# Expert phase of a routed FFN: per-tile gather semaphores, split evacuation of the transposed rows, and earlier splitting of the first W2

A Trainium2 kernel in raw Bass, reviewed for correctness before it was run.

## The reference

~~~python
import numpy as np
import jax
import jax.numpy as jnp
def _softmax(x, axis=-1):
    return jax.nn.softmax(x, axis=axis)
def _gelu(x):
    return jax.nn.gelu(x, approximate=True)
def _silu(x):
    return jax.nn.silu(x)
def _sigmoid(x):
    return jax.nn.sigmoid(x)
def _layernorm(x, axis=-1, eps=1e-05):
    m = jnp.mean(x, axis=axis, keepdims=True)
    v = jnp.var(x, axis=axis, keepdims=True)
    return (x - m) / jnp.sqrt(v + eps)
def _scatter_add(tgt, idx, src, axis=0):
    return tgt.at[idx].add(src)
def _segment_sum(src, seg, n):
    return jax.ops.segment_sum(src, seg, n)
kernel_name = 'mk_vit_tower_d1_tok_img768_r4_cad461'
def setup_inputs(seed: int=0):
    np.random.seed(seed)
    _w = jnp.asarray
    def _rec_inputs():
        import jax
        import jax.numpy as jnp
        _rk = jax.random.key(seed)
        x = -0.00016672 + 0.999947 * jax.random.normal(jax.random.fold_in(_rk, 1), (64, 3, 96, 96), jnp.float32)
        return x
    x = _rec_inputs()
    def _L0_tok_setup():
        import jax, jax.numpy as jnp
        import numpy as np
        B, C, H, W = (64, 3, 96, 96)
        P = 16
        NH, NW = (H // P, W // P)
        N = NH * NW
        PATCH_DIM = C * P * P
        DIM = 192
        def _layernorm(x, g, b, eps=1e-05):
            mu = jnp.mean(x, axis=-1, keepdims=True)
            var = jnp.var(x, axis=-1, keepdims=True)
            return (x - mu) * jax.lax.rsqrt(var + eps) * g + b
        key = jax.random.key(seed)
        ks = jax.random.split(key, 8)
        img = jax.random.normal(ks[0], (B, C, H, W), dtype=jnp.float32)
        ln1_g = jnp.ones((PATCH_DIM,), jnp.float32)
        ln1_b = jnp.zeros((PATCH_DIM,), jnp.float32)
        W_lin = jax.random.normal(ks[1], (PATCH_DIM, DIM), jnp.float32) / np.sqrt(PATCH_DIM)
        b_lin = jnp.zeros((DIM,), jnp.float32)
        ln2_g = jnp.ones((DIM,), jnp.float32)
        ln2_b = jnp.zeros((DIM,), jnp.float32)
        pos_embedding = jax.random.normal(ks[2], (1, N + 1, DIM), jnp.float32)
        cls_token = jax.random.normal(ks[3], (1, 1, DIM), jnp.float32)
        return {'img': img, 'ln1_g': ln1_g, 'ln1_b': ln1_b, 'W_lin': W_lin, 'b_lin': b_lin, 'ln2_g': ln2_g, 'ln2_b': ln2_b, 'pos_embedding': pos_embedding, 'cls_token': cls_token}
    _L0_tok_all = _L0_tok_setup()
    _L0_tok_in = {k: v for k, v in _L0_tok_all.items() if k in ('ln1_g', 'ln1_b', 'W_lin', 'b_lin', 'ln2_g', 'ln2_b', 'pos_embedding', 'cls_token')}
    del _L0_tok_all
    def _L0_attn_setup():
        import jax, jax.numpy as jnp
        import numpy as np
        B, T, D = (2, 512, 192)
        H, K, V = (8, 64, 96)
        F = 32
        def positional_features(positions, feature_size, seq_length):
            nb = feature_size // 2
            pow_rate = np.exp(np.log(seq_length + 1) / nb).astype(np.float32)
            center_widths = pow_rate ** jnp.arange(1, nb + 1, dtype=jnp.float32) - 1.0
            emb = (center_widths[None, :] > jnp.abs(positions)[:, None]).astype(jnp.float32)
            return jnp.concatenate([emb, jnp.sign(positions)[:, None] * emb], axis=-1)
        def relative_shift(x):
            b, h, t1, t2 = x.shape
            x = jnp.pad(x, ((0, 0), (0, 0), (0, 0), (1, 0)))
            x = x.reshape(b, h, t2 + 1, t1)[:, :, 1:, :].reshape(b, h, t1, t2)
            return x[..., :(t2 + 1) // 2]
        key = jax.random.key(seed)
        ks = jax.random.split(key, 9)
        w = lambda k, shape: jax.random.normal(k, shape, jnp.float32) * 0.02
        return {'x': jax.random.normal(ks[0], (B, T, D), jnp.float32), 'Wq': w(ks[1], (D, H * K)), 'Wk': w(ks[2], (D, H * K)), 'Wv': w(ks[3], (D, H * V)), 'Wrk': w(ks[4], (F, H * K)), 'r_w_bias': w(ks[5], (H, K)), 'r_r_bias': w(ks[6], (H, K)), 'Wo': w(ks[7], (H * V, D)), 'bo': jnp.zeros((D,), jnp.float32)}
    _L0_attn_all = _L0_attn_setup()
    _L0_attn_in = {k: v for k, v in _L0_attn_all.items() if k in ('Wq', 'Wk', 'Wv', 'Wrk', 'r_w_bias', 'r_r_bias', 'Wo', 'bo')}
    del _L0_attn_all
    def _L0_ffn_setup():
        import jax, jax.numpy as jnp
        import numpy as np
        DIM = 192
        NUM_EXPERTS = 8
        TOP_K = 2
        MLP_RATIO = 4
        CAPACITY_RATIO = 1.25
        key = jax.random.key(seed)
        ks = jax.random.split(key, 6)
        B, N, C = (16, 256, DIM)
        H = MLP_RATIO * C
        s_in = 1.0 / np.sqrt(C)
        s_h = 1.0 / np.sqrt(H)
        return {'x': jax.random.normal(ks[0], (B, N, C), dtype=jnp.float32), 'Wg': jax.random.normal(ks[1], (C, NUM_EXPERTS), dtype=jnp.float32) * s_in, 'W1': jax.random.normal(ks[2], (NUM_EXPERTS, C, H), dtype=jnp.float32) * s_in, 'b1': jnp.zeros((NUM_EXPERTS, H), dtype=jnp.float32), 'W2': jax.random.normal(ks[3], (NUM_EXPERTS, H, C), dtype=jnp.float32) * s_h, 'b2': jnp.zeros((NUM_EXPERTS, C), dtype=jnp.float32)}
    _L0_ffn_all = _L0_ffn_setup()
    _L0_ffn_in = {k: v for k, v in _L0_ffn_all.items() if k in ('Wg', 'W1', 'b1', 'W2', 'b2')}
    del _L0_ffn_all
    return {'x': x, 'L0_tok_ln1_g': _L0_tok_in['ln1_g'], 'L0_tok_ln1_b': _L0_tok_in['ln1_b'], 'L0_tok_W_lin': _L0_tok_in['W_lin'], 'L0_tok_b_lin': _L0_tok_in['b_lin'], 'L0_tok_ln2_g': _L0_tok_in['ln2_g'], 'L0_tok_ln2_b': _L0_tok_in['ln2_b'], 'L0_tok_pos_embedding': _L0_tok_in['pos_embedding'], 'L0_tok_cls_token': _L0_tok_in['cls_token'], 'L0_attn_Wq': _L0_attn_in['Wq'], 'L0_attn_Wk': _L0_attn_in['Wk'], 'L0_attn_Wv': _L0_attn_in['Wv'], 'L0_attn_Wrk': _L0_attn_in['Wrk'], 'L0_attn_r_w_bias': _L0_attn_in['r_w_bias'], 'L0_attn_r_r_bias': _L0_attn_in['r_r_bias'], 'L0_attn_Wo': _L0_attn_in['Wo'], 'L0_attn_bo': _L0_attn_in['bo'], 'L0_ffn_Wg': _L0_ffn_in['Wg'], 'L0_ffn_W1': _L0_ffn_in['W1'], 'L0_ffn_b1': _L0_ffn_in['b1'], 'L0_ffn_W2': _L0_ffn_in['W2'], 'L0_ffn_b2': _L0_ffn_in['b2']}
def reference(x, L0_tok_ln1_g, L0_tok_ln1_b, L0_tok_W_lin, L0_tok_b_lin, L0_tok_ln2_g, L0_tok_ln2_b, L0_tok_pos_embedding, L0_tok_cls_token, L0_attn_Wq, L0_attn_Wk, L0_attn_Wv, L0_attn_Wrk, L0_attn_r_w_bias, L0_attn_r_r_bias, L0_attn_Wo, L0_attn_bo, L0_ffn_Wg, L0_ffn_W1, L0_ffn_b1, L0_ffn_W2, L0_ffn_b2):
    import jax
    import jax.numpy as jnp
    def _L0_tok_ref(img, ln1_g, ln1_b, W_lin, b_lin, ln2_g, ln2_b, pos_embedding, cls_token):
        import jax, jax.numpy as jnp
        import numpy as np
        B, C, H, W = (64, 3, 96, 96)
        P = 16
        NH, NW = (H // P, W // P)
        N = NH * NW
        PATCH_DIM = C * P * P
        DIM = 192
        def _layernorm(x, g, b, eps=1e-05):
            mu = jnp.mean(x, axis=-1, keepdims=True)
            var = jnp.var(x, axis=-1, keepdims=True)
            return (x - mu) * jax.lax.rsqrt(var + eps) * g + b
        b = img.shape[0]
        x = img.reshape(b, C, NH, P, NW, P)
        x = jnp.transpose(x, (0, 2, 4, 3, 5, 1))
        x = x.reshape(b, N, PATCH_DIM)
        x = _layernorm(x, ln1_g, ln1_b)
        x = jnp.einsum('bnp,pd->bnd', x, W_lin) + b_lin
        x = _layernorm(x, ln2_g, ln2_b)
        cls = jnp.broadcast_to(cls_token, (b, 1, DIM))
        x = jnp.concatenate([cls, x], axis=1)
        x = x + pos_embedding[:, :N + 1]
        return x
    def _L0_attn_ref(x, Wq, Wk, Wv, Wrk, r_w_bias, r_r_bias, Wo, bo):
        import jax, jax.numpy as jnp
        import numpy as np
        B, T, D = (2, 512, 192)
        H, K, V = (8, 64, 96)
        F = 32
        def positional_features(positions, feature_size, seq_length):
            nb = feature_size // 2
            pow_rate = np.exp(np.log(seq_length + 1) / nb).astype(np.float32)
            center_widths = pow_rate ** jnp.arange(1, nb + 1, dtype=jnp.float32) - 1.0
            emb = (center_widths[None, :] > jnp.abs(positions)[:, None]).astype(jnp.float32)
            return jnp.concatenate([emb, jnp.sign(positions)[:, None] * emb], axis=-1)
        def relative_shift(x):
            b, h, t1, t2 = x.shape
            x = jnp.pad(x, ((0, 0), (0, 0), (0, 0), (1, 0)))
            x = x.reshape(b, h, t2 + 1, t1)[:, :, 1:, :].reshape(b, h, t1, t2)
            return x[..., :(t2 + 1) // 2]
        b, t, _ = x.shape
        q = (x @ Wq).reshape(b, t, H, K).transpose(0, 2, 1, 3) * K ** (-0.5)
        k = (x @ Wk).reshape(b, t, H, K).transpose(0, 2, 1, 3)
        v = (x @ Wv).reshape(b, t, H, V).transpose(0, 2, 1, 3)
        content = jnp.einsum('bhtk,bhsk->bhts', q + r_w_bias[None, :, None, :], k)
        positions = jnp.arange(-t + 1, t, dtype=jnp.float32)
        pos_emb = positional_features(positions, F, t)
        r_k = (pos_emb @ Wrk).reshape(2 * t - 1, H, K)
        rel = jnp.einsum('bhtk,rhk->bhtr', q + r_r_bias[None, :, None, :], r_k)
        rel = relative_shift(rel)
        attn = jax.nn.softmax(content + rel, axis=-1)
        out = jnp.einsum('bhts,bhsv->bhtv', attn, v)
        out = out.transpose(0, 2, 1, 3).reshape(b, t, H * V)
        return out @ Wo + bo
    def _L0_ffn_ref(x, Wg, W1, b1, W2, b2):
        import jax, jax.numpy as jnp
        import numpy as np
        DIM = 192
        NUM_EXPERTS = 8
        TOP_K = 2
        MLP_RATIO = 4
        CAPACITY_RATIO = 1.25
        B, N, C = x.shape
        E = W1.shape[0]
        K = TOP_K
        T = B * N
        cap = int(CAPACITY_RATIO * T * K / E)
        xf = x.reshape(T, C)
        logits = xf @ Wg
        topv, topi = jax.lax.top_k(logits, K)
        w = jax.nn.softmax(topv, axis=-1)
        priority = w[:, 0]
        order = jnp.argsort(-priority)
        e_ids = topi[order].reshape(T * K)
        w_ord = w[order].reshape(T * K)
        tok_rep = jnp.repeat(order, K)
        oh = jax.nn.one_hot(e_ids, E, dtype=jnp.int32)
        pos = (jnp.cumsum(oh, axis=0) * oh).sum(-1) - 1
        keep = pos < cap
        slot = jnp.where(keep, e_ids * cap + pos, E * cap)
        buf = jnp.zeros((E * cap + 1, C), xf.dtype).at[slot].set(xf[tok_rep])
        buf_e = buf[:E * cap].reshape(E, cap, C)
        h = jax.nn.gelu(jnp.einsum('ecd,edh->ech', buf_e, W1) + b1[:, None, :], approximate=False)
        out = jnp.einsum('ech,ehd->ecd', h, W2) + b2[:, None, :]
        out_flat = jnp.concatenate([out.reshape(E * cap, C), jnp.zeros((1, C), xf.dtype)], axis=0)
        y_assign = out_flat[slot] * (w_ord * keep.astype(xf.dtype))[:, None]
        y = jnp.zeros((T, C), xf.dtype).at[tok_rep].add(y_assign)
        return y.reshape(B, N, C)
    h = _L0_tok_ref(x, L0_tok_ln1_g, L0_tok_ln1_b, L0_tok_W_lin, L0_tok_b_lin, L0_tok_ln2_g, L0_tok_ln2_b, L0_tok_pos_embedding, L0_tok_cls_token)
    h = h + _L0_attn_ref(_layernorm(h, axis=-1), L0_attn_Wq, L0_attn_Wk, L0_attn_Wv, L0_attn_Wrk, L0_attn_r_w_bias, L0_attn_r_r_bias, L0_attn_Wo, L0_attn_bo)
    h = h + _L0_ffn_ref(_layernorm(h, axis=-1), L0_ffn_Wg, L0_ffn_W1, L0_ffn_b1, L0_ffn_W2, L0_ffn_b2)
    return h
_drawn_inputs = setup_inputs
def setup_inputs(seed=0):
    import zlib
    import numpy as np
    out = dict(_drawn_inputs(seed))
    spreads = {'L0_tok_ln1_g': (1.0, 0.2),
     'L0_tok_ln1_b': (0.0, 0.1),
     'L0_tok_b_lin': (0.0, 0.1),
     'L0_tok_ln2_g': (1.0, 0.2),
     'L0_tok_ln2_b': (0.0, 0.1),
     'L0_attn_bo': (0.0, 0.1),
     'L0_ffn_b1': (0.0, 0.1),
     'L0_ffn_b2': (0.0, 0.1)}
    factors = {'L0_attn_Wq': 6.086,
     'L0_attn_Wk': 4.636,
     'L0_attn_Wrk': 8.0,
     'L0_attn_r_w_bias': 7.579,
     'L0_attn_r_r_bias': 8.0}
    for name, (base, spread) in spreads.items():
        noise = np.random.default_rng([zlib.crc32(name.encode()), seed]).standard_normal(out[name].shape)
        drawn = base * np.exp(spread * noise) if base else spread * noise
        out[name] = jnp.asarray(drawn.astype(out[name].dtype))
    for name, factor in factors.items():
        out[name] = (out[name] * factor).astype(out[name].dtype)
    return out
~~~

## The kernel before

This version passed the check below.

Parts that the change does not touch are left out, as marked.

~~~python
from contextlib import ExitStack
import numpy as np
import concourse.bass as bass
from concourse import mybir
F32 = mybir.dt.float32
BF16 = mybir.dt.bfloat16
FP16 = mybir.dt.float16
F32R = mybir.dt.float32r
I32 = mybir.dt.int32
ALU = mybir.AluOpType
ACT = mybir.ActivationFunctionType
AX = mybir.AxisListType
B, C, IMG, PATCH = 64, 3, 96, 16
NH = IMG // PATCH
D = 192
T = NH * NH + 1
H, K, V, F = 8, 64, 96, 32
R = 2 * T - 1
E, HID = 8, 4 * D
CAP = int(1.25 * B * T * 2 / E)
EPS = 1e-5
IPG = 3
G = IPG * T
NG = -(-B // IPG)
STEPS = NG // 2
ROWS = NG * G
LAST = B * T - (NG - 1) * G
G2 = 2 * G
KD = D // 2
HB = H // 2
WIDE = 640
SKEW = WIDE - 1
REL_IMG = T * SKEW
SPLIT = 96
PD = C * PATCH * PATCH
PC = PD // 128
XF = NH * PD
TAIL = 4
XW = D + TAIL
NT = -(-CAP // 128)
HALF = CAP // 2
HC = HID // 128
NQKV = 2 * H * K + H * V
HIGH_BY_DVE = (1, 3)
N_EARLY, N_CONST, N_QKV, N_AW = 5, 17, 12, 7
UNITS = NH * NH // 2
NF = NH // 2
WAYS, LEVELS = 16, 6
LEAST = -0.25 - 2.0 ** -24
HALF_ULP = 2.0 ** -25
BY_DVE = 12
BY_ACT = NG - BY_DVE
REPEATS = ((0, 6), (12, 17), (17, 22), (6, 12))
TURN = [g for a, z in REPEATS for g in range(a, z)]
FAR = 4096.0
FOLD = 1221
BIG = 1.0e6
# ... lines 58 to 60 left out
BLOCKS = ((0, 0), (0, 1), (0, 2), (1, 0), (1, 1))
def head_at(j):
    return j % HB * 2 + j // HB
def is_step(s, n):
    return isinstance(s, int) and s == n
def tile_rows(i):
    return min(128, CAP - 128 * i)
def build(nc, x, ln1_g, ln1_b, W_lin, b_lin, ln2_g, ln2_b, pos_embedding, cls_token,
          Wq, Wk, Wv, Wrk, r_w_bias, r_r_bias, Wo, bo, Wg, W1, b1, W2, b2,
          c_ident, c_block, c_ind, c_pos, c_iota, c_upper, c_real, c_tok, c_blank, out):
    h_dram = nc.dram_tensor("h_tokens", [ROWS, D], F32).ap()
    rel_dram = nc.dram_tensor("rel_scores", [NG * IPG * REL_IMG + WIDE], F32).ap()
    xr_dram = nc.dram_tensor("routed_rows", [ROWS, XW], F32).ap()
    sums = nc.dram_tensor("running_sums", [B * T + NT * 128, D], F32).ap()
    with ExitStack() as ctx:
        def sb(name, shape, dt=F32):
            return ctx.enter_context(nc.sbuf_tensor(name, shape, dt))
        phase = ctx.enter_context(ExitStack())
        def early(name, shape, dt=F32):
            return phase.enter_context(nc.sbuf_tensor(name, shape, dt))
        def sem(name):
            return ctx.enter_context(nc.semaphore(name))
        PS = ctx.enter_context(nc.psum_tensor("PS", [128, 8, 512], F32))
# ... lines 84 to 219 left out
        narrow = narrow_stage.enter_context(nc.sbuf_tensor("narrow", [128, 60 * D], F32))
# ... lines 221 to 338 left out
        s_dig = sem("digit_psum")
        s_thr = sem("threshold_ready")
        s_ab = sem("kept_classes_ready")
        s_pre = sem("kept_before_psum")
        s_inexp = sem("positions_in_expert_ready")
        s_dest = sem("second_dest_values_ready")
        s_hot = sem("slot_one_hots_ready")
        s_tab = sem("slot_table_psum")
        s_gid = sem("slot_table_ready")
        s_xs = sem("routed_rows_stored")
        s_b2w = sem("output_bias_weighted")
        s_xe0 = sem("expert_rows_cleared")
        s_ex0 = [sem(f"first_rows_gathered{n}") for n in range(NT)]
        s_ex = [sem(f"expert_rows_loaded{p}") for p in range(2)]
        s_eb = [sem(f"expert_biases_loaded{p}") for p in range(2)]
        s_w1r = sem("w1_loaded")
        s_w2r = sem("w2_loaded")
        s_w1h = sem("w1_high")
        s_w1l = sem("w1_low")
        s_w2h = sem("w2_high")
        s_w2l = sem("w2_low")
        s_xep = sem("xeT_psum")
        s_xeh = sem("xeT_high")
        s_xel = sem("xeT_low")
        s_hp = sem("hidden_psum")
        s_hg = sem("hidden_ready")
        s_hl = sem("hidden_low_ready")
        s_yp = sem("y_psum")
        s_ye = sem("y_scaled")
        s_zw = sem("w1_low_zeros")
        s_acc0 = sem("sums_cleared")
        s_acc = sem("sums_gathered")
        s_ys = sem("y_scattered")
        s_h2 = sem("rows_with_attention_stored")
        s_out = sem("out_started")
        def bc(ap, shape):
            return ap.to_broadcast(shape)
        def heads(bank, n):
            return PS[0:G, bank:bank + 2, :].rearrange("p a (h t) -> p (a h) t", h=HB)[:, :, 0:n]
        def hidden_bank(c):
            return 2 + 2 * (c % 3)
        def both_banks(bank):
            return PS[:, bank:bank + 2, :].rearrange("p a n -> p (a n)")[:, 0:CAP]
        blk = ctx.enter_context(nc.Block())
        @blk.sync
        def _(sp):
# ... lines 385 to 424 left out
            for j in range(NH // 2):
                for f in range(2):
                    if (j, f) == (NH // 2 - 1, 1):
                        sp.wait_ge(s_ht_last, 1)
                    else:
                        sp.wait_ge(s_ht, 2 * j + f + 1)
                    for u in range(2):
# ... lines 432 to 447 left out
            for j in range(NH // 2):
                sp.wait_ge(s_ho[j], 96 if j == 0 else 64)
            hg = h_dram.rearrange("(g p) d -> p g d", p=G)
            for a, b_ in ((0, 2), (2, NG)):
                sp.dma_start(h_all[0:SPLIT, a:b_], hg[0:SPLIT, a:b_]).then_inc(s_h, 16)
                sp.dma_start(h_all[SPLIT:G, a:b_], hg[SPLIT:G, a:b_]).then_inc(s_h, 16)
                sp.wait_ge(s_h, 32 if a == 0 else 64)
            def rows_of(start, n, pitch):
                return rel_dram[bass.ds(start, n * pitch)].rearrange("(p w) -> p w", w=pitch)[:, 0:H * R]
            def rel_roundtrip(s):
# ... lines 458 to 464 left out
                for g in range(2):
                    base = (2 * s + g) * (IPG * REL_IMG) + T - 1
                    sp.wait_ge(s_ro[g], 16 * 6 * (s + 1))
                    if not isinstance(s, int) or s:
                        sp.wait_ge(s_sc[g], s)
                    for p0, p1 in ((0, SPLIT), (SPLIT, G)):
# ... lines 471 to 483 left out
            def load_w2(e):
                sp.dma_start(w2r[:, :, :], W2[bass.ds(e, 1)].rearrange("a (c p) d -> p (a c) d", p=128)
                             ).then_inc(s_w2r, 16)
            def load_biases(e, p):
# ... lines 488 to 504 left out
            for p in range(2):
                load_biases(p, p)
            def load_next(e, p, more):
                sp.wait_ge(s_w1h, e)
                sp.wait_ge(s_w1l, e)
                load_w1(e)
                sp.wait_ge(s_w2h, e)
                sp.wait_ge(s_w2l, e)
                load_w2(e)
                if more:
                    sp.wait_ge(s_hg, e * HC)
                    sp.wait_ge(s_w2l, e)
                    sp.wait_ge(s_b2w, e)
                    load_biases(e + 1, 1 - p)
            load_next(1, 1, True)
            with sp.Fori(1, E // 2 - 1) as i:
                load_next(i * 2, 0, True)
                load_next(i * 2 + 1, 1, True)
            load_next(E - 2, 0, True)
            load_next(E - 1, 1, False)
            sp.wait_ge(s_ys, 16 * NT * (E - 1))
            sp.dma_start(out.rearrange("(p n) d -> p (n d)", p=64),
                         sums[0:B * T].rearrange("(p n) d -> p (n d)", p=64)).then_inc(s_out, 16)
            sp.wait_ge(s_out, 16)
            sp.wait_ge(s_ys, 16 * NT * E)
        @blk.tensor
        def _(pe):
# ... lines 532 to 559 left out
            for c in range(PC):
                pe.matmul(PS[:, 7, 0:D], bc(bb1[:, c:c + 1], [128, 128]), W_raw[:, c, :], start=(c == 0), stop=False)
            pe.matmul(PS[:, 7, 0:D], ones[0:1, :], blin[:, :], start=False, stop=True).then_inc(s_brow, 1)
            pe.wait_ge(s_wc, 1)
            for u in range(len(units)):
# ... lines 565 to 570 left out
            for m in range(HB):
                last = pe.matmul(PS[:, 6, m * R:(m + 1) * R], wrk[:, m * 128:(m + 1) * 128], pos_f[:, :],
                                 start=(m == 0), stop=(m == HB - 1), skip_group_check=True)
            last.then_inc(s_rkp, 1)
            def rows_transposed(s):
                pe.wait_ge(s_xn, s + 1)
                if not is_step(s, 0):
                    pe.wait_ge(s_v[1], s)
                for g in range(2):
# ... lines 580 to 583 left out
            def project(m2, w0, bank, done):
                for m in (2 * m2, 2 * m2 + 1):
                    for nth, (w, b_) in enumerate(BLOCKS):
                        lhsT = (wh, wl)[w][:, b_, w0 + m * 128:w0 + (m + 1) * 128]
                        last = pe.matmul(PS[:, bank, (m % 2) * G2:(m % 2 + 1) * G2], lhsT, xT[:, b_, :],
                                         start=(nth == 0 and m % 2 == 0), stop=(nth == len(BLOCKS) - 1),
                                         skip_group_check=True)
                last.then_inc(done, 1)
            def relative(g):
# ... lines 593 to 651 left out
            def step(s):
# ... lines 653 to 712 left out
                if here:
                    if not before_:
                        pe.wait_ge(s_k, 2)
                    values(1)
                if before_:
                    for g in range(2):
                        pe.wait_ge(s_ot[g], s)
                        if here:
                            pe.wait_ge(s_v[0], s + 1)
                        else:
                            pe.wait_ge(s_h1[g], s - 1)
                        output_product(g)
                if here:
# ... lines 726 to 730 left out
                    if before_:
                        pe.wait_ge(s_ot[0], s)
                    else:
                        pe.wait_ge(s_re[0], 1)
                    content(1)
                if before_:
                    if not here:
                        pe.wait_ge(s_o[1], s)
                    gate_rows(s - 1)
# ... lines 740 to 750 left out
            for a, z in REPEATS:
                if a < BY_DVE:
                    pe.wait_ge(s_mp, 2 if a == 0 else 3)
                else:
                    pe.wait_ge(s_mpr, 1 if a == BY_DVE else 2)
                for g in range(a, z):
                    pe.transpose(PS[:, g // 4, (g % 4) * G:(g % 4 + 1) * G],
                                 mpb[:, g, :, :].rearrange("p e k -> p (e k)"), ident[0:G, 0:G]).then_inc(s_mpt, 1)
            for n in range(LEVELS):
                pe.wait_ge(s_enough, n + 1)
                pe.matmul(PS[:, 6, 0:1], sums_to[:, n, :], enough[:, n:n + 1], start=(n == 0), stop=True,
                          skip_group_check=True).then_inc(s_dig, 1)
            pe.wait_ge(s_thr, LEVELS)
            pe.transpose(PS[0:G, 6, 128:256], bc(last_in[:, :], [128, G]), ident[:, :]).then_inc(s_dig, 1)
            pe.wait_ge(s_ab, 1)
            width = 2 * E
            pe.matmul(PS[0:G, 7, 0:NG * width], upperb[:, :], ab[:, :, :, :].rearrange("p g c e -> p (g c e)"),
                      start=True, stop=False, skip_group_check=True)
            for g in range(NG):
                one = ab[:, g:g + 1, :, :].rearrange("p a c e -> p a (c e)")
                last = pe.matmul(PS[0:G, 7, (g + 1) * width:(NG + 1) * width].rearrange("p (a c) -> p a c", c=width),
                                 onesb[:, :], bc(one, [G, NG - g, width]), start=False, stop=True,
                                 skip_group_check=True)
            last.then_inc(s_pre, 1)
            for j in range(2 * NG):
                if j == NG:
                    pe.wait_ge(s_dest, 1)
                pe.wait_ge(s_hot, j + 3)
                last = pe.matmul(PS[:, 0, 0:E * NT], onehot[:, j, :], dest[:, j, :, :].rearrange("p e n -> p (e n)"),
                                 start=(j == 0), stop=(j == 2 * NG - 1))
            last.then_inc(s_tab, 1)
            def first_rows():
                for i in range(NT):
                    pe.wait_ge(s_ex0[i], 16)
                    n = tile_rows(i)
                    for k in range(2):
                        last = pe.transpose(PS[:, 2 * k + i // 4, 128 * (i % 4):128 * (i % 4) + n],
                                            xe[0:n, 0, i, k * 64:k * 64 + 128], ident[0:n, 0:n])
                last.then_inc(s_xep, 1)
            def expert_rows(e, p, i2, e_before=None):
                pe.wait_ge(s_ex[p], (i2 + p) * (16 * NT))
                for k in range(2):
                    if k == 1 and e_before is not None:
                        pe.wait_ge(s_hg, e_before * HC + 4)
                    for i in range(NT):
                        n = tile_rows(i)
                        last = pe.transpose(PS[:, 2 * k + i // 4, 128 * (i % 4):128 * (i % 4) + n],
                                            xe[0:n, p, i, k * 64:k * 64 + 128], ident[0:n, 0:n])
                last.then_inc(s_xep, 1)
            def hidden(e, first):
                pe.wait_ge(s_xeh, e + 1)
                pe.wait_ge(s_xel, e + 1)
                pe.wait_ge(s_w1h, e + 1)
                pe.wait_ge(s_w1l, e + 1)
                if first:
                    pe.wait_ge(s_zw, 1)
                for c in range(HC):
                    if c == 1 and not first:
                        pe.wait_ge(s_ye, e * NT)
                    if c >= 3:
                        pe.wait_ge(s_hg, e * HC + c - 2)
                    w = slice(c * 128, (c + 1) * 128)
                    for n in range(2):
                        for nth, (hl, b_) in enumerate(BLOCKS):
                            last = pe.matmul(PS[:, hidden_bank(c) + n, 0:HALF], (w1h, w1l)[hl][:, b_, w],
                                             xeT[:, b_, n * HALF:(n + 1) * HALF],
                                             start=(nth == 0), stop=(nth == len(BLOCKS) - 1))
                    last.then_inc(s_hp, 1)
            def results(e):
                pe.wait_ge(s_w2h, e + 1)
                pe.wait_ge(s_w2l, e + 1)
                pe.wait_ge(s_hg, e * HC + HC - 1)
                pe.wait_ge(s_hl, e * HC + HC - 1)
                for i in range(NT):
                    bank = 4 + i % 4
                    n = tile_rows(i)
                    if i >= 4:
                        pe.wait_ge(s_ye, e * NT + i - 3)
                    both = lambda w: w.rearrange("p a d -> p (a d)")
                    at = slice(128 * i, 128 * i + n)
                    for c in range(HC):
                        if i == 0 and c == HC - 1:
                            pe.wait_ge(s_hg, e * HC + HC)
                            pe.wait_ge(s_hl, e * HC + HC)
                        pe.matmul(PS[0:n, bank, 0:D], hTl[:, c, at], w2hl[:, c, 0, :], start=(c == 0), stop=False,
                                  skip_group_check=True)
                        last = pe.matmul(PS[0:n, bank, 0:2 * D], hTh[:, c, at], both(w2hl[:, c, :, :]),
                                         start=False, stop=(c == HC - 1), skip_group_check=True)
                    last.then_inc(s_yp, 1)
            first_rows()
            hidden(0, True)
            expert_rows(1, 1, 0, 0)
            results(0)
            with pe.Fori(0, E // 2 - 1) as i:
                hidden(i * 2 + 1, False)
                expert_rows(i * 2 + 2, 0, i + 1, i * 2 + 1)
                results(i * 2 + 1)
                hidden(i * 2 + 2, False)
                expert_rows(i * 2 + 3, 1, i + 1, i * 2 + 2)
                results(i * 2 + 2)
            hidden(E - 1, False)
            results(E - 1)
        @blk.scalar
        def _(act):
            for u in range(UNITS):
                act.wait_ge(s_tT, u + 1)
                if u >= 2:
                    act.wait_ge(s_tz, u - 1)
                nc.scalar.copy(xTt[:, u % 2, :, :].rearrange("p (a c) n -> p a (c n)", a=2),
                               PS[:, 2 * (u % 2):2 * (u % 2) + 2, 0:384]).then_inc(s_tTa, 1)
            def rows_transposed(s):
                act.wait_ge(s_xTp, s + 1)
                nc.scalar.copy(xT[:, 0:2, :].rearrange("p k n -> p (k n)"), PS[:, 2, 0:2 * G2]).then_inc(s_xTh, 1)
            def queries(s, q, bias, done):
                for m in range(HB):
# ... lines 866 to 890 left out
            def gate_rows(s):
                act.wait_ge(s_xrp, s + 1)
                nc.scalar.copy(xnT[:, :, :].rearrange("p k n -> p (k n)"), PS[0:KD, 3, 0:2 * G2]).then_inc(s_xrT, 1)
            def logits(s):
                act.wait_ge(s_lp, s + 1)
                nc.scalar.copy(logit[:, bass.ds(2 * s, 2), :],
                               PS[0:G, 3, 0:2 * E].rearrange("p (g e) -> p g e", g=2)).then_inc(s_l, 1)
            act.wait_ge(s_qkv, 16 * N_QKV)
            nc.scalar.copy(wh[:, :, :], wraw[:, :, :]).then_inc(s_wh, 1)
            act.wait_ge(s_aw, 16 * N_AW)
            nc.scalar.copy(woh[:, :, :], wo[:, :, :]).then_inc(s_woh, 1)
            rows_transposed(0)
            def step(s):
                here = not is_step(s, STEPS)
                before_ = not is_step(s, 0)
                if before_:
                    probs(s - 1, 0)
                if before_ and not is_step(s, 1):
                    logits(s - 2)
                if here:
# ... lines 911 to 936 left out
            for a, z in REPEATS[1:3]:
                nc.scalar.copy(mpb[:, a:z], repeat(a, z)).then_inc(s_mpr, 1)
            for b_ in range(BY_DVE // 4, -(-NG // 4)):
                act.wait_ge(s_mpt, TURN.index(min(4 * b_ + 3, NG - 1)) + 1)
                a = 4 * (b_ - BY_DVE // 4) * G
                n = min(4, NG - 4 * b_) * G
                last = nc.scalar.copy(mp_act[:, a:a + n], PS[:, b_, 0:n])
            last.then_inc(s_mpr, 1)
            act.wait_ge(s_mpr, 3)
            for n in range(LEVELS):
                if n == 0:
                    act.wait_ge(s_ktab, 1)
                else:
                    act.wait_ge(s_thr, n)
                nc.scalar.activation(junk_a[:, :], mp_act[:, :], ACT.Sign, bias=thr[:, n:n + 1], scale=-1.0,
                                     accum_out=sgn_sum[:, n:n + 1]).then_inc(s_sgn, 1)
            def w1_high(e):
                act.wait_ge(s_w1r, e * 64 + 64)
                if not is_step(e, 0):
                    act.wait_ge(s_hp, e * HC)
                nc.scalar.copy(w1h[:, :, :], w1r[:, :, :]).then_inc(s_w1h, 1)
            def rows_high(e):
                act.wait_ge(s_xep, e + 1)
                for k in range(2):
                    last = nc.scalar.copy(xeT[:, k, :], both_banks(2 * k))
                last.then_inc(s_xeh, 1)
            def expert(e, p, i2, first):
                act.wait_ge(s_w2r, e * 16 + 16)
                if not first:
                    act.wait_ge(s_yp, e * NT)
                act.wait_ge(s_eb[p], i2 * 32 + 32)
                nc.scalar.copy(w2hl[:, :, 0, :], w2r[:, :, :]).then_inc(s_w2h, 1)
                for c in range(HC):
                    act.wait_ge(s_hp, e * HC + c + 1)
                    src = PS[:, hidden_bank(c):hidden_bank(c) + 2, 0:HALF]
                    if not first or c >= 2:
                        act.wait_ge(s_hl, e * HC + c - 1)
                    last = nc.scalar.activation(hf[:, c % 2, :].rearrange("p (a n) -> p a n", a=2), src, ACT.Gelu,
                                                bias=b1s[:, p, c:c + 1])
                    if c not in HIGH_BY_DVE:
                        last = nc.scalar.activation(hTh[:, c, :].rearrange("p (a n) -> p a n", a=2), src, ACT.Gelu,
                                                    bias=b1s[:, p, c:c + 1])
                    last.then_inc(s_hg, 1)
                    if c == 1:
                        act.wait_ge(s_wsel, e + 1)
                        for n in range(NT):
                            last = nc.scalar.activation(b2w[:, n, :], b2e[:, p, :], ACT.Copy,
                                                        scale=wsel[:, p, n:n + 1])
                        last.then_inc(s_b2w, 1)
            w1_high(0)
            rows_high(0)
            expert(0, 0, 0, True)
            rows_high(1)
            w1_high(1)
            with act.Fori(0, E // 2 - 1) as i:
                for p in (1, 0):
                    e = i * 2 + 2 - p
                    expert(e, p, i + 1 - p, False)
                    rows_high(e + 1)
                    w1_high(e + 1)
            expert(E - 1, 1, E // 2 - 1, False)
        @blk.vector
        def _(dve):
# ... lines 1000 to 1041 left out
            for c in range(PC):
                last = v.tensor_tensor(W_cen[:, c, :], W_cen[:, c, :], PS[:, 6, 0:D], ALU.subtract)
            last.then_inc(s_wc, 1)
            for w in range(NH):
# ... lines 1046 to 1093 left out
            v.tensor_tensor(wl[64:128, 1, :], wraw[64:128, 2, :], wh[64:128, 2, :].bitcast(F32),
                            ALU.subtract).then_inc(s_wl, 1)
            dve.wait_ge(s_rkp, 1)
            v.tensor_copy(rk[:, :, :].rearrange("p m r -> p (m r)"), PS[:, 6, 0:HB * R]).then_inc(s_rk, 1)
# ... lines 1098 to 1108 left out
            def rows_low(s):
                dve.wait_ge(s_xTh, s + 1)
                ch(v.tensor_tensor(xT[:, 2, :], PS[:, 2, G2:2 * G2], xT[:, 1, :].bitcast(F32), ALU.subtract))
                v.tensor_tensor(xT[0:64, 1, :], PS[0:64, 2, 0:G2], xT[0:64, 0, :].bitcast(F32),
                                ALU.subtract).then_inc(s_xT, 1)
            def keys(s):
                for m2 in range(2):
# ... lines 1116 to 1118 left out
            def softmax(s):
                for g in range(2):
# ... lines 1121 to 1132 left out
                    v.tensor_tensor(a3, a3, bc(mx[:, g, :].rearrange("p (h a) -> p h a", a=1), [G, H, T]),
                                    ALU.subtract).then_inc(s_sh[g], 1)
            def masked(s):
                for g in range(2):
# ... lines 1137 to 1149 left out
            def outputs_low(s, g):
                dve.wait_ge(s_oth[g], s + 1)
                part = lambda t: t[:, g, :].rearrange("p (a n) -> p a n", a=2)
                v.tensor_tensor(part(oTl), PS[:, (6, 4)[g]:(8, 6)[g], 0:3 * G], part(oTh).bitcast(F32),
                                ALU.subtract).then_inc(s_ot[g], 1)
            def residual(s):
                dve.wait_ge(s_hb, s + 1)
# ... lines 1157 to 1164 left out
                for g in range(2):
# ... lines 1166 to 1170 left out
                    v.tensor_scalar(xn2[:, g, :], h_all[:, 2 * s + g, :], mv2[:, g, 0:1], rs2[:, g:g + 1],
                                    ALU.subtract, ALU.mult).then_inc(s_xr[g], 1)
            def step(s):
                here = not is_step(s, STEPS)
# ... lines 1175 to 1196 left out
            dve.wait_ge(s_woh, 1)
            v.tensor_tensor(wol[:, :, :], wo[:, :, :], woh[:, :, :].bitcast(F32), ALU.subtract).then_inc(s_wol, 1)
            dve.wait_ge(s_h, 64)
            step(0)
# ... lines 1201 to 1220 left out
            ch(v.tensor_reduce(m2[:, :], l2[:, :, :], AX.X, ALU.max))
            v.tensor_tensor(ex[:, :], m2[:, :], m1[:, :], ALU.subtract).then_inc(s_d, 1)
            lowest(l2[:, :, :], m2)
            dve.wait_ge(s_e, 1)
# ... lines 1225 to 1242 left out
            ch(v.scalar_tensor_tensor(tokc[:, :], tok[:, :], 2.0, tokp[:, :], ALU.mult, ALU.mult))
            ch(v.scalar_tensor_tensor(tokc[:, :], tokp[:, :], FOLD - 2.0, tokc[:, :], ALU.mult, ALU.subtract))
            ch(v.tensor_tensor(tokc[:, :], tokc[:, :], tok[:, :], ALU.add))
            ch(v.scalar_tensor_tensor(tokc[:, :], tokc[:, :], 1.0, real[:, :], ALU.add, ALU.mult))
            def search(n):
                if n == 0:
                    dve.wait_ge(s_mpt, NG)
                else:
                    dve.wait_ge(s_dig, n)
                    v.tensor_tensor(thr[:, n:n + 1], PS[:, 6, 0:1], try_at[:, n:n + 1], ALU.add).then_inc(s_thr, 1)
# ... lines 1253 to 1281 left out
            ch(v.tensor_tensor(above[:, :, :], bc(posk[:, :].rearrange("p (j a) -> p j a", a=1), [G, 2 * NG, NT + 1]),
                               bc(bars[:, :].rearrange("p (a n) -> p a n", a=1), [G, 2 * NG, NT + 1]), ALU.is_ge))
            v.tensor_tensor(ohq[:, :, :], above[:, :, 0:NT], above[:, :, 1:NT + 1], ALU.subtract)
            ch(v.tensor_reduce(tiles[:, :], above[:, :, 1:NT], AX.X, ALU.add))
            ch(v.tensor_tensor(ohv[:, :, :].rearrange("p (k g) n -> p k g n", k=2),
# ... lines 1287 to 1302 left out
                                   ALU.is_equal, ALU.mult)
            v.tensor_scalar(valid[:, :, :].rearrange("p e n -> p (e n)"), tab, 0.0, None, ALU.not_equal)
            ch(v.scalar_tensor_tensor(tid[:, :], tneg[:, :], 2.0, tab, ALU.mult, ALU.add))
            ch(v.scalar_tensor_tensor(tvoid[:, :], tfold[:, :], -1.0, tvoid[:, :], ALU.add, ALU.add))
            v.tensor_tensor(gid[:, :, :].rearrange("p e n -> p (e n)"), tid[:, :], tvoid[:, :], ALU.add
                            ).then_inc(s_gid, 1)
            def w1_low(e):
                dve.wait_ge(s_w1h, e + 1)
                v.tensor_tensor(w1l[:, 0, :], w1r[:, 0, :], w1h[:, 0, :].bitcast(F32), ALU.subtract)
                v.tensor_tensor(w1l[64:128, 1, :], w1r[64:128, 2, :], w1h[64:128, 2, :].bitcast(F32),
                                ALU.subtract).then_inc(s_w1l, 1)
            def rows_low(e, p):
                dve.wait_ge(s_xeh, e + 1)
                ch(v.tensor_tensor(xeT[:, 2, :], both_banks(2), xeT[:, 1, :].bitcast(F32), ALU.subtract))
                v.tensor_tensor(xeT[0:64, 1, :], both_banks(0)[0:64], xeT[0:64, 0, :].bitcast(F32),
                                ALU.subtract).then_inc(s_xel, 1)
            def routing(e, p, i):
                t = lambda n: xe[:, p, :, D + n]
                ch(v.tensor_scalar(first[:, p, :], t(2), eidx[:, bass.ds(e, 1)], None, ALU.is_equal))
                ch(v.tensor_tensor(wtmp[:, p, :], first[:, p, :], t(0), ALU.mult))
                ch(v.tensor_scalar(first[:, p, :], first[:, p, :], -1.0, 1.0, ALU.mult, ALU.add))
                ch(v.tensor_tensor(wsel[:, p, :], first[:, p, :], t(1), ALU.mult))
                ch(v.tensor_tensor(wsel[:, p, :], wsel[:, p, :], wtmp[:, p, :], ALU.add))
                v.tensor_tensor(wsel[:, p, :], wsel[:, p, :],
                                valid[:, bass.ds(e, 1), :].rearrange("p a n -> p (a n)"), ALU.mult).then_inc(s_wsel, 1)
            def hidden_low(e, p):
                dve.wait_ge(s_w2h, e + 1)
                v.tensor_tensor(w2hl[:, :, 1, :], w2r[:, :, :], w2hl[:, :, 0, :].bitcast(F32), ALU.subtract
                                ).then_inc(s_w2l, 1)
                for c in range(HC):
                    dve.wait_ge(s_hg, e * HC + c + 1)
                    if c in HIGH_BY_DVE:
                        ch(v.tensor_copy(hTh[:, c, :], hf[:, c % 2, :]))
                    v.tensor_tensor(hTl[:, c, :], hf[:, c % 2, :], hTh[:, c, :].bitcast(F32), ALU.subtract
                                    ).then_inc(s_hl, 1)
            def results(e, p, i, more):
                dve.wait_ge(s_b2w, e + 1)
                if not more:
                    dve.wait_ge(s_acc, 16 * NT)
                    ch(v.tensor_tensor(b2w[:, :, :], b2w[:, :, :], acc[:, :, :], ALU.add))
                if not is_step(i, 0):
                    dve.wait_ge(s_ys, (e - 1) * (16 * NT))
                for n in range(NT):
                    if more and n == 2:
                        w1_low(e + 1)
                    dve.wait_ge(s_yp, e * NT + n + 1)
                    r = tile_rows(n)
                    last = v.scalar_tensor_tensor(ye[0:r, p, n, :], PS[0:r, 4 + n % 4, D:2 * D],
                                                  wsel[0:r, p, n:n + 1], b2w[0:r, n, :], ALU.mult, ALU.add)
                    if n in (0, 2):
                        continue
                    ch(last)
                    for m in (n - 1, n) if n in (1, 3) else (n,):
                        r = tile_rows(m)
                        v.scalar_tensor_tensor(ye[0:r, p, m, :], PS[0:r, 4 + m % 4, 0:D], wsel[0:r, p, m:m + 1],
                                               ye[0:r, p, m, :], ALU.mult, ALU.add).then_inc(s_ye, 1)
            v.memset(w1l[0:64, 1, :].bitcast(F32), 0.0).then_inc(s_zw, 1)
            w1_low(0)
            rows_low(0, 0)
            routing(0, 0, 0)
            hidden_low(0, 0)
            rows_low(1, 1)
            results(0, 0, 0, True)
            routing(1, 1, 0)
            with dve.Fori(0, E // 2 - 1) as i:
                for p in (1, 0):
                    e = i * 2 + 2 - p
                    hidden_low(e, p)
                    rows_low(e + 1, 1 - p)
                    results(e, p, i + 1 - p, True)
                    routing(e + 1, 1 - p, i + 1)
            hidden_low(E - 1, 1)
            results(E - 1, 1, E // 2 - 1, False)
        @blk.gpsimd
        def _(pool):
# ... lines 1378 to 1381 left out
            p_.iota(group_of[:, :, :], [[1, E], [0, WAYS]], base=0, channel_multiplier=0,
                    allow_small_or_imprecise_dtypes=True)
            p_.iota(slot_no[:, :, :], [[0, E], [128, NT]], base=B * T + 1, channel_multiplier=1,
                    allow_small_or_imprecise_dtypes=True)
            p_.iota(iota_b[:, :], [[1, 128]], base=int(-FAR), channel_multiplier=0,
                    allow_small_or_imprecise_dtypes=True).then_inc(s_iota, 1)
            pool.wait_ge(s_setv, 1)
            def rstd1(j):
# ... lines 1390 to 1456 left out
                             bc(ohv[:, NG:2 * NG].rearrange("p j (a n) -> p j a n", a=1), [G, NG, E, NT]),
                             ALU.mult).then_inc(s_dest, 1)
            def gather(e):
                p = e % 2
                if e >= 2:
                    pool.wait_ge(s_xep, e - 1)
                    pool.wait_ge(s_wsel, e - 1)
                for n in range(NT):
                    r = tile_rows(n)
                    p_.indirect_dma_start(xe[0:r, p, n, :], None, xr_dram,
                                          bass.IndirectOffsetOnAxis(ap=gid[0:r, e, n:n + 1], axis=0),
                                          bounds_check=B * T - 1, oob_is_err=False
                                          ).then_inc(s_ex[p] if e else s_ex0[n], 16)
            def scatter(e):
                if e == 0:
                    pool.wait_ge(s_h2, 80)
                else:
                    pool.wait_ge(s_ys, 16 * NT * e)
                if e == E - 1:
                    for n in range(NT):
                        r = tile_rows(n)
                        p_.indirect_dma_start(acc[0:r, n, :], None, sums,
                                              bass.IndirectOffsetOnAxis(ap=gid[0:r, e, n:n + 1], axis=0),
                                              bounds_check=B * T - 1, oob_is_err=False).then_inc(s_acc, 16)
                    pool.wait_ge(s_out, 16)
                for n in range(NT):
                    r = tile_rows(n)
                    pool.wait_ge(s_ye, e * NT + n + 1)
                    at = bass.IndirectOffsetOnAxis(ap=gid[0:r, e, n:n + 1], axis=0)
                    if e == E - 1:
                        p_.indirect_dma_start(out, at, ye[0:r, e % 2, n, :], None, bounds_check=B * T - 1,
                                              oob_is_err=False).then_inc(s_ys, 16)
                    else:
                        p_.indirect_dma_start(sums, at, ye[0:r, e % 2, n, :], None,
                                              bounds_check=B * T + NT * 128 - 1, oob_is_err=True,
                                              compute_op=ALU.add).then_inc(s_ys, 16)
            pool.wait_ge(s_gid, 1)
            pool.wait_ge(s_xs, 32)
            pool.wait_ge(s_xe0, 1)
            gather(0)
            p_.memset(acc[:, :, :], 0.0).then_inc(s_acc0, 1)
            gather(1)
            gather(2)
# ... lines 1500 to 1504 left out
_INS = ["x", "L0_tok_ln1_g", "L0_tok_ln1_b", "L0_tok_W_lin", "L0_tok_b_lin", "L0_tok_ln2_g", "L0_tok_ln2_b",
# ... lines 1506 to 1528 left out
def kernel(**inputs):
    import concourse.bacc as bacc
    from concourse.bass_utils import run_bass_kernel_spmd
    nc = bacc.Bacc("TRN2", target_bir_lowering=False, num_devices=1)
    arrays, args = {}, []
    feed = [(n, np.ascontiguousarray(inputs[n])) for n in _INS] + list(constants().items())
    for name, a in feed:
# ... lines 1536 to 1547 left out
        args.append(nc.dram_tensor(name, a.shape, mybir.dt.from_np(a.dtype), kind="ExternalInput").ap())
    args.append(nc.dram_tensor("out", (B * T, D), F32, kind="ExternalOutput").ap())
# ... lines 1550 to 1553 left out
~~~

## The change

The change shortens the start and the end of the expert phase. ScalarE copies the two transposed row blocks in the order 1, 0 and signals each, so VectorE can form the low part of block 1 while ScalarE copies block 0. ScalarE copies the high part of the first expert's W2 before it waits for the transposed rows, and SyncE holds the next weight loads until the first transposes are done. In the last expert the gathered running sums are added tile by tile, on per-tile semaphores that also serve the first gather.

~~~diff
--- before.py
+++ after.py
@@ -347,9 +347,9 @@
         s_gid = sem("slot_table_ready")
         s_xs = sem("routed_rows_stored")
         s_b2w = sem("output_bias_weighted")
         s_xe0 = sem("expert_rows_cleared")
-        s_ex0 = [sem(f"first_rows_gathered{n}") for n in range(NT)]
+        s_one = [sem(f"tile_gathered{n}") for n in range(NT)]
         s_ex = [sem(f"expert_rows_loaded{p}") for p in range(2)]
         s_eb = [sem(f"expert_biases_loaded{p}") for p in range(2)]
         s_w1r = sem("w1_loaded")
         s_w2r = sem("w2_loaded")
@@ -366,9 +366,8 @@
         s_yp = sem("y_psum")
         s_ye = sem("y_scaled")
         s_zw = sem("w1_low_zeros")
         s_acc0 = sem("sums_cleared")
-        s_acc = sem("sums_gathered")
         s_ys = sem("y_scattered")
         s_h2 = sem("rows_with_attention_stored")
         s_out = sem("out_started")
         def bc(ap, shape):
@@ -515,8 +514,9 @@
                     sp.wait_ge(s_hg, e * HC)
                     sp.wait_ge(s_w2l, e)
                     sp.wait_ge(s_b2w, e)
                     load_biases(e + 1, 1 - p)
+            sp.wait_ge(s_xep, 1)
             load_next(1, 1, True)
             with sp.Fori(1, E // 2 - 1) as i:
                 load_next(i * 2, 0, True)
                 load_next(i * 2 + 1, 1, True)
@@ -780,9 +780,9 @@
                                  start=(j == 0), stop=(j == 2 * NG - 1))
             last.then_inc(s_tab, 1)
             def first_rows():
                 for i in range(NT):
-                    pe.wait_ge(s_ex0[i], 16)
+                    pe.wait_ge(s_one[i], 16)
                     n = tile_rows(i)
                     for k in range(2):
                         last = pe.transpose(PS[:, 2 * k + i // 4, 128 * (i % 4):128 * (i % 4) + n],
                                             xe[0:n, 0, i, k * 64:k * 64 + 128], ident[0:n, 0:n])
@@ -797,9 +797,9 @@
                         last = pe.transpose(PS[:, 2 * k + i // 4, 128 * (i % 4):128 * (i % 4) + n],
                                             xe[0:n, p, i, k * 64:k * 64 + 128], ident[0:n, 0:n])
                 last.then_inc(s_xep, 1)
             def hidden(e, first):
-                pe.wait_ge(s_xeh, e + 1)
+                pe.wait_ge(s_xeh, e * 2 + 2)
                 pe.wait_ge(s_xel, e + 1)
                 pe.wait_ge(s_w1h, e + 1)
                 pe.wait_ge(s_w1l, e + 1)
                 if first:
@@ -956,17 +956,19 @@
                     act.wait_ge(s_hp, e * HC)
                 nc.scalar.copy(w1h[:, :, :], w1r[:, :, :]).then_inc(s_w1h, 1)
             def rows_high(e):
                 act.wait_ge(s_xep, e + 1)
-                for k in range(2):
-                    last = nc.scalar.copy(xeT[:, k, :], both_banks(2 * k))
-                last.then_inc(s_xeh, 1)
-            def expert(e, p, i2, first):
+                for k in (1, 0):
+                    nc.scalar.copy(xeT[:, k, :], both_banks(2 * k)).then_inc(s_xeh, 1)
+            def w2_high(e, first):
                 act.wait_ge(s_w2r, e * 16 + 16)
                 if not first:
                     act.wait_ge(s_yp, e * NT)
+                nc.scalar.copy(w2hl[:, :, 0, :], w2r[:, :, :]).then_inc(s_w2h, 1)
+            def expert(e, p, i2, first):
+                if not first:
+                    w2_high(e, False)
                 act.wait_ge(s_eb[p], i2 * 32 + 32)
-                nc.scalar.copy(w2hl[:, :, 0, :], w2r[:, :, :]).then_inc(s_w2h, 1)
                 for c in range(HC):
                     act.wait_ge(s_hp, e * HC + c + 1)
                     src = PS[:, hidden_bank(c):hidden_bank(c) + 2, 0:HALF]
                     if not first or c >= 2:
@@ -983,8 +985,9 @@
                             last = nc.scalar.activation(b2w[:, n, :], b2e[:, p, :], ACT.Copy,
                                                         scale=wsel[:, p, n:n + 1])
                         last.then_inc(s_b2w, 1)
             w1_high(0)
+            w2_high(0, True)
             rows_high(0)
             expert(0, 0, 0, True)
             rows_high(1)
             w1_high(1)
@@ -1311,10 +1314,11 @@
                 v.tensor_tensor(w1l[:, 0, :], w1r[:, 0, :], w1h[:, 0, :].bitcast(F32), ALU.subtract)
                 v.tensor_tensor(w1l[64:128, 1, :], w1r[64:128, 2, :], w1h[64:128, 2, :].bitcast(F32),
                                 ALU.subtract).then_inc(s_w1l, 1)
             def rows_low(e, p):
-                dve.wait_ge(s_xeh, e + 1)
-                ch(v.tensor_tensor(xeT[:, 2, :], both_banks(2), xeT[:, 1, :].bitcast(F32), ALU.subtract))
+                dve.wait_ge(s_xeh, e * 2 + 1)
+                v.tensor_tensor(xeT[:, 2, :], both_banks(2), xeT[:, 1, :].bitcast(F32), ALU.subtract)
+                dve.wait_ge(s_xeh, e * 2 + 2)
                 v.tensor_tensor(xeT[0:64, 1, :], both_banks(0)[0:64], xeT[0:64, 0, :].bitcast(F32),
                                 ALU.subtract).then_inc(s_xel, 1)
             def routing(e, p, i):
                 t = lambda n: xe[:, p, :, D + n]
@@ -1336,18 +1340,18 @@
                     v.tensor_tensor(hTl[:, c, :], hf[:, c % 2, :], hTh[:, c, :].bitcast(F32), ALU.subtract
                                     ).then_inc(s_hl, 1)
             def results(e, p, i, more):
                 dve.wait_ge(s_b2w, e + 1)
-                if not more:
-                    dve.wait_ge(s_acc, 16 * NT)
-                    ch(v.tensor_tensor(b2w[:, :, :], b2w[:, :, :], acc[:, :, :], ALU.add))
                 if not is_step(i, 0):
                     dve.wait_ge(s_ys, (e - 1) * (16 * NT))
                 for n in range(NT):
                     if more and n == 2:
                         w1_low(e + 1)
+                    r = tile_rows(n)
+                    if not more:
+                        dve.wait_ge(s_one[n], 32)
+                        ch(v.tensor_tensor(b2w[0:r, n, :], b2w[0:r, n, :], acc[0:r, n, :], ALU.add))
                     dve.wait_ge(s_yp, e * NT + n + 1)
-                    r = tile_rows(n)
                     last = v.scalar_tensor_tensor(ye[0:r, p, n, :], PS[0:r, 4 + n % 4, D:2 * D],
                                                   wsel[0:r, p, n:n + 1], b2w[0:r, n, :], ALU.mult, ALU.add)
                     if n in (0, 2):
                         continue
@@ -1465,9 +1469,9 @@
                     r = tile_rows(n)
                     p_.indirect_dma_start(xe[0:r, p, n, :], None, xr_dram,
                                           bass.IndirectOffsetOnAxis(ap=gid[0:r, e, n:n + 1], axis=0),
                                           bounds_check=B * T - 1, oob_is_err=False
-                                          ).then_inc(s_ex[p] if e else s_ex0[n], 16)
+                                          ).then_inc(s_ex[p] if e else s_one[n], 16)
             def scatter(e):
                 if e == 0:
                     pool.wait_ge(s_h2, 80)
                 else:
@@ -1476,9 +1480,9 @@
                     for n in range(NT):
                         r = tile_rows(n)
                         p_.indirect_dma_start(acc[0:r, n, :], None, sums,
                                               bass.IndirectOffsetOnAxis(ap=gid[0:r, e, n:n + 1], axis=0),
-                                              bounds_check=B * T - 1, oob_is_err=False).then_inc(s_acc, 16)
+                                              bounds_check=B * T - 1, oob_is_err=False).then_inc(s_one[n], 16)
                     pool.wait_ge(s_out, 16)
                 for n in range(NT):
                     r = tile_rows(n)
                     pool.wait_ge(s_ye, e * NT + n + 1)
~~~

## The check

The check is the build for the chip, then a run in the instruction-level simulator with its race detector on. The run must end, and the outputs must be finite and agree with the reference within bounds. The ways it can end:

A. it passes
B. a data race: two accesses to the same memory (SBUF, PSUM or DRAM) that nothing orders, a PSUM bank conflict among them
C. a semaphore race: a wait that different increments can meet, or an increment or clear that is not ordered with a wait and can change what the wait sees
D. deadlock or hang: instructions wait on each other for ever, whether the build finds the cycle, the simulator stops, or the run times out
E. NaN or inf turns up in an output or on the way
F. wrong values: finite, but they differ from the reference by more than the check allows
G. a read of memory that was never written or still holds another tile's data, or an access out of bounds
H. the build refuses the kernel: no space, an operand or instruction that the hardware rules do not allow, or a check of the builder such as low-precision accumulation
I. the chip stops the program with an error

## The review, before the run

Constants: CAP = 740, NT = 6 (the last tile has 100 rows), HC = 6, E = 8.

**1. `rows_low` on VectorE, the riskiest place.** The first subtraction reads `xeT[:, 1, :]` and the second writes `xeT[0:64, 1, :]`. The old `ch(...)` stood between them. The new wait, `dve.wait_ge(s_xeh, e * 2 + 2)`, follows ScalarE and says nothing about the first VectorE instruction. What remains is a write-after-read on one in-order engine.

The first subtraction's output, `xeT[:, 2, :]`, is disjoint from the second's operands, so there is no read-after-write or write-after-write. The Trainium skill (VectorE: DVE Perf Modes) reports stale same-engine data for read-after-write, and says the next operation waits for the pipe to empty. By that account an earlier read is finished before a later write.

A detector that wants completion before start for every pair would still report it. The attention `rows_low` and `wtmp` in `routing` keep `ch` on exactly this kind of edge, which is a warning. PE's reads of block 2 rest on in-order completion behind `s_xel`, as `w1_low` already does with `s_w1l`.

**2. `s_xeh` counts.** `rows_high` runs for e = 0, 1 and, over three trips of two, e = 2..7. That is eight calls with two increments each. After expert e the value is 2e+2. PE waits `e * 2 + 2`; VectorE waits 2e+1, then 2e+2. With k in (1, 0), value 2e+1 means block 1 is copied, which is what the first subtraction reads. All increments come from ScalarE in order.

**3. PSUM banks.** While ScalarE copies banks 0–1, VectorE reads banks 2–3. It reads banks 0–1 only after 2e+2. PE is then in `results` on banks 4–7, or waiting. `hidden` c = 0 writes banks 2–3 only after `s_xel`. No bank is shared.

**4. `s_one[n]`.** `gather(0)` brings each to 16 and the sums gather to 32. The second DMA is issued after `s_ys` reaches 16·6·7, which lies behind PE's wait for 16 through the transposes, results and scatters. Neither wait can be met by the wrong increment.

**5. Per-tile `acc`.** The wait for 32 covers `acc[0:r, n, :]`. The `ch` orders the in-place `b2w` add before the `scalar_tensor_tensor` that reads it. Rows 100–127 of tile 5 are no longer added and are never used. Skipped out-of-range rows keep the memset zeros. Pool issues all six gathers before waiting on `s_out` or `s_ye`, so VectorE waiting for them makes no cycle.

**6. `w2_high(0, True)` moved up.** It needs `s_w2r` at 16, from SyncE's first W2 load. Its own `s_w2h` releases `load_next(1)`. Later experts still wait for `s_yp` at e·NT before overwriting `w2hl`; moving `s_eb` after the copy affects only the biases. The allocation is not shown. If `w2hl` shares bytes with a slot-table buffer, the copy is no longer ordered behind `s_xep`. `w1_high(0)` already writes its buffer at that point, which makes sharing unlikely.

**7. `sp.wait_ge(s_xep, 1)`.** PE reaches it through `gather(0)`, which needs `s_gid`, `s_xs` and `s_xe0`. The visible SyncE work after this wait is only later weights and biases and the final output copy, so no cycle is visible.

**8. `xeT` reuse.** `rows_high(e+1)` waits for transposes that PE issues after `hidden(e)`, so its readers have finished.

**9. Numerics.** The same subtractions and additions are made in the same order per element. Shapes and dtypes are unchanged.

Least trust: the missing chain in `rows_low`. In-order operand reads make it correct as a matter of values; the remaining doubt is how strict the detector is.

A 58%, B 31%, C 2%, D 3%, E 1%, F 2%, G 1%, H 1%, I 1%.

Forecast: A

## The result

The version failed with a data race.

~~~text
RaceCondition: Single-core race (core 0)
WRITE(xeT) without proper synchronization with prior op READ(xeT) which is DVE instruction #771, but this WRITE is only synchronized with DVE instructions through #767.
Prior Instruction I-3477 : DVE TensorTensor wait:S[xeT_high]>=1 out=[dt.float32r@xeT_set+1480:[[2220, 128], [1, 740]]] in=[dt.float32@PS_set+1024:[[4096, 128], [1, 740]], dt.float32@xeT_set+740:[[2220, 128], [1, 740]]] op=AluOpType.subtract 
Current Instruction I-3479 : DVE TensorTensor wait:S[xeT_high]>=2 out=[dt.float32r@xeT_set+740:[[2220, 64], [1, 740]]] in=[dt.float32@PS_set:[[4096, 64], [1, 740]], dt.float32@xeT_set:[[2220, 64], [1, 740]]] op=AluOpType.subtract  update:S[xeT_low]++1
~~~

## The repair

A later version passed the same check. Against the failing version:

~~~diff
--- before.py
+++ after.py
@@ -1310,19 +1310,19 @@
             v.tensor_tensor(gid[:, :, :].rearrange("p e n -> p (e n)"), tid[:, :], tvoid[:, :], ALU.add
                             ).then_inc(s_gid, 1)
             def w1_low(e):
                 dve.wait_ge(s_w1h, e + 1)
                 v.tensor_tensor(w1l[:, 0, :], w1r[:, 0, :], w1h[:, 0, :].bitcast(F32), ALU.subtract)
                 v.tensor_tensor(w1l[64:128, 1, :], w1r[64:128, 2, :], w1h[64:128, 2, :].bitcast(F32),
                                 ALU.subtract).then_inc(s_w1l, 1)
             def rows_low(e, p):
                 dve.wait_ge(s_xeh, e * 2 + 1)
-                v.tensor_tensor(xeT[:, 2, :], both_banks(2), xeT[:, 1, :].bitcast(F32), ALU.subtract)
+                ch(v.tensor_tensor(xeT[:, 2, :], both_banks(2), xeT[:, 1, :].bitcast(F32), ALU.subtract))
                 dve.wait_ge(s_xeh, e * 2 + 2)
                 v.tensor_tensor(xeT[0:64, 1, :], both_banks(0)[0:64], xeT[0:64, 0, :].bitcast(F32),
                                 ALU.subtract).then_inc(s_xel, 1)
             def routing(e, p, i):
                 t = lambda n: xe[:, p, :, D + n]
                 ch(v.tensor_scalar(first[:, p, :], t(2), eidx[:, bass.ds(e, 1)], None, ALU.is_equal))
                 ch(v.tensor_tensor(wtmp[:, p, :], first[:, p, :], t(0), ALU.mult))
                 ch(v.tensor_scalar(first[:, p, :], first[:, p, :], -1.0, 1.0, ALU.mult, ALU.add))
                 ch(v.tensor_tensor(wsel[:, p, :], first[:, p, :], t(1), ALU.mult))
~~~

## Why

The fault is in `rows_low` on VectorE. The first subtraction, `v.tensor_tensor(xeT[:, 2, :], both_banks(2), xeT[:, 1, :].bitcast(F32), ALU.subtract)`, reads block 1 of `xeT`. The second writes `xeT[0:64, 1, :]`, the lower 64 partitions of that same block. The change took `ch(...)` off the first subtraction and put `dve.wait_ge(s_xeh, e * 2 + 2)` between the two.

The tool's addresses give the overlap. One partition row of `xeT` is 2220 elements, three blocks of 740. The prior instruction reads `xeT_set+740` on 128 partitions and writes `xeT_set+1480`. The current one writes `xeT_set+740` on 64 partitions. The shared bytes are 740 elements on partitions 0 to 63: a write after a read, both by VectorE.

The waits in the message are `S[xeT_high]>=1` and `S[xeT_high]>=2`. These are `e * 2 + 1` and `e * 2 + 2` at e = 0, so the report concerns `rows_low(0, 0)`. The code is the same for every expert.

The new wait does not order the pair. `s_xeh` is raised only by ScalarE, after its copies of block 1 and block 0. The second copy waits for nothing that the first subtraction does. Reaching 2 therefore shows that block 0 is written, not that the subtraction has finished reading block 1.

The message says VectorE is synchronized through #767, while the read is #771. A likely account is the route from the `gid` addition: `s_gid` to Pool, the gather to PE, `s_xep` to ScalarE, `s_xeh` back to VectorE. Counting vector operations from `gid` gives the memset of `w1l`, two subtractions in `w1_low(0)`, then the first subtraction of `rows_low(0, 0)`. That is four on, and 767 + 4 = 771. The tool does not state how it numbers, so the match is an inference.

The neighbouring `w1_low` runs two subtractions without `ch` and is not reported. Its two outputs and their inputs are disjoint, so it needs no order inside the pair.

The repair changes one line: it puts `ch(...)` back around the first subtraction. The new wait, the order of ScalarE's copies and the per-tile semaphores all stay, and the check passes. So that edge alone was at fault, and the other parts of the change had nothing to do with it. The version before had the same two subtractions with `ch` and also passed.

The body of `ch` is left out above. The three runs show that with it on this pair of VectorE instructions the detector finds the order it requires. How it makes that order cannot be read from the printed code. The runs do not show whether any value would have been wrong without it, because the simulator stopped at the race.

## On a chip

Harm on a chip is not shown. The Trainium skill (VectorE: DVE Perf Modes) measures stale data for a same-engine read after a write with no semaphore between, and gives no measurement for a write after a read like this one. It also says that an instruction that is not held may start before the earlier one has drained, so the overlap is not excluded either.

## The review in hindsight

The review put the right place first, named it as deserving the least trust and gave B 31%, but chose A.

A step that went too far is "By that account an earlier read is finished before a later write", resting on "the next operation waits for the pipe to empty". The VectorE page adds that the drain is not a data-visibility fence and that an instruction which is not held starts earlier. Under its model the second subtraction does not look held behind the first: both start in quadrant 0 for inputs and output. The page therefore did not close the suspicion.

The review then set the detector aside with "the remaining doubt is how strict the detector is". The code gave evidence on this. In `routing`, `ch(v.tensor_tensor(wtmp[:, p, :], first[:, p, :], t(0), ALU.mult))` stands directly before an instruction that overwrites `first`, a same-engine write after a read. The review saw that and called it only a warning, though the removed `ch` in `rows_low` guarded the same kind of edge.

It was right that the `s_xeh` wait "follows ScalarE and says nothing about the first VectorE instruction". The runs show nothing against its other sections: the repair left those parts of the change alone and passed.

## What to carry to other kernels

When a wait replaces an explicit same-engine ordering, ask which instruction's completion the new wait proves. A wait on an increment that another engine's compute instruction makes speaks for that engine's own compute up to the increment and for what it had waited for before; it says nothing of an instruction of the waiting engine that is not among those. In Bass, treat a write after a read of the same bytes between consecutive instructions of one engine as needing an order; the race detector of this check required one here. Before dropping such an order, list the bytes that each instruction reads and writes; the two subtractions in `w1_low`, which went without it here, share none.
